# A change to a kernel

A Trainium2 kernel in Tile. Each change is traced through the code before it is run; then its result is given, and at the end why.

## The inputs

From the reference program:

~~~python
kernel_name = 'mk_recurrent_d1_jaxref_r8_570c44'
def setup_inputs(seed: int=0):
    np.random.seed(seed)
    _w = jnp.asarray
    def _L0_attn_setup():
        import jax, jax.numpy as jnp
        import numpy as np
        BLOCK_H = 32
        BLOCK_W = 32
        N_FEAT = 512
        K_FEAT = 512
        key = jax.random.key(seed)
        k1, k2, k3 = jax.random.split(key, 3)
        data = jax.random.normal(k1, (4, 128, K_FEAT), dtype=jnp.float32)
        weight = jax.random.normal(k2, (N_FEAT, K_FEAT), dtype=jnp.float32) * 0.02
        nb, kb = (N_FEAT // BLOCK_H, K_FEAT // BLOCK_W)
        block_pattern = jax.random.randint(k3, (nb, kb), 0, 2, dtype=jnp.int32)
        mask = jnp.repeat(jnp.repeat(block_pattern, BLOCK_H, axis=0), BLOCK_W, axis=1)
        return {'data': data, 'weight': weight, 'mask': mask}
    _L0_attn_in = _L0_attn_setup()
    def _L0_ffn_setup():
        import jax, jax.numpy as jnp
        import numpy as np
        RMS_EPS = 1e-05
        key = jax.random.key(seed)
        k1, k2, k3, k4 = jax.random.split(key, 4)
        B, S, H, I = (1, 256, 512, 1792)
        x = jax.random.normal(k1, (B, S, H), dtype=jnp.float32)
        ln_w = jnp.ones((H,), dtype=jnp.float32)
        gate_w = jax.random.normal(k2, (I, H), dtype=jnp.float32) * 0.02
        up_w = jax.random.normal(k3, (I, H), dtype=jnp.float32) * 0.02
        down_w = jax.random.normal(k4, (H, I), dtype=jnp.float32) * 0.02
        return {'x': x, 'ln_w': ln_w, 'gate_w': gate_w, 'up_w': up_w, 'down_w': down_w}
    _L0_ffn_in = _L0_ffn_setup()
    _d = {'L0_attn_data': _L0_attn_in['data'], 'L0_attn_weight': _L0_attn_in['weight'], 'L0_attn_mask': _L0_attn_in['mask'], 'L0_ffn_ln_w': _L0_ffn_in['ln_w'], 'L0_ffn_gate_w': _L0_ffn_in['gate_w'], 'L0_ffn_up_w': _L0_ffn_in['up_w'], 'L0_ffn_down_w': _L0_ffn_in['down_w']}
    _x0 = _d['L0_attn_data']
    _d['L0_attn_data'] = jax.random.normal(jax.random.fold_in(jax.random.key(seed), 1), (2, 1024, 512), dtype=_x0.dtype)
    del _x0
    return _d
~~~

## The kernel

This version passes the check below. Parts that the changes do not touch are left out, as marked.

~~~python
from contextlib import ExitStack
import concourse.bass as bass
import concourse.tile as tile
from concourse import mybir
from concourse.masks import make_identity
from concourse._compat import with_exitstack
F32 = mybir.dt.float32
I32 = mybir.dt.int32
AF = mybir.ActivationFunctionType
ALU = mybir.AluOpType
AX = mybir.AxisListType
P = 128
W = 512
# ... lines 14 to 28 left out
):
    nc = tc.nc
    NT, H = x.shape
    KC = H // P
    G = gu.shape[0]
    NTT = NT // W
    TT = W // P
    assert KC == 4 and NTT == 4
    h_dram = tc.dram_tile([7, G, 2, P, W], F32, name="h_dram")
    s_dram = tc.dram_tile([KC, NTT, P, W], F32, name="s_dram")
    rms_dram = tc.dram_tile([NT], F32, name="rms_dram")
    fac_dram = tc.dram_tile([4, 2, W], F32, name="fac_dram")
    acc_dram = tc.dram_tile([G + 1, P, 4, W], F32, name="acc_dram")
    dw_dram = tc.dram_tile([4, P, G, 256], F32, name="dw_dram")
    const = ctx.enter_context(tc.tile_pool(name="const", bufs=1))
    small = ctx.enter_context(tc.tile_pool(name="small", bufs=2))
    big = ctx.enter_context(tc.tile_pool(name="big", bufs=1))
    ps = ctx.enter_context(tc.tile_pool(name="ps", bufs=1, space=bass.MemoryType.PSUM))
    HD = {1: 0, 2: 1, 3: 2, 5: 3, 6: 4, 7: 5, 4: 6}
    events = []
    EARLY = {}
    def at(pos, fn, *args):
        events.append((pos, len(events), fn, args))
    RINGS = (("B1", 7), ("B2", 7), ("B6", 7), ("B5", 7), ("B7", 7), ("B3", 7), ("B4", 7),
             ("acc", 8), ("v5", 9), ("vc", 4), ("s5", 2), ("s2", 2),
             ("a1", 6), ("free", 3), ("q", 5), ("s", 4), ("c1", 4), ("tmp", 6))
    mem = big.tile([P, sum(n for _, n in RINGS), W], F32, tag="mem", name="mem")
    ring, first_slot = {}, {}
    for tag, n in RINGS:
        first_slot[tag] = sum(m for _, m in ring.values())
        ring[tag] = [0, n]
    F = first_slot
    def slot(tag, name=None):
        i, n = ring[tag]
        ring[tag][0] += 1
        return mem[:, first_slot[tag] + i % n, :]
    def slots(i, n):
        return mem[:, i : i + n, :]
    PSB = {"X": 3, "Y": 2, "Z": 1, "V": 2}
    def bank(tag, name):
        return ps.tile([P, W], F32, tag=tag, name=name, bufs=PSB[tag])
    def add(eng, o, a, b, op=ALU.add):
        eng.tensor_tensor(o, a, b, op)
    dve, pool, act = nc.vector, nc.gpsimd, nc.scalar
    lnw_sb = const.tile([P, KC], F32, tag="lnw", name="lnw_sb")
    eps2 = const.tile([P, 1], F32, tag="eps2", name="eps2")
    stat_0 = const.tile([P, 1], F32, tag="stat_0", name="stat_0")
# ... lines 76 to 82 stand in the diff
        make_identity(nc, ident)
        nc.scalar.activation(stat_0, eps2, AF.Sqrt)
        nc.gpsimd.memset(ones, 1.0)
        nc.gpsimd.memset(blockones, 0.0)
        for b in range(P // BLK):
            nc.gpsimd.memset(blockones[b * BLK : (b + 1) * BLK, b * BLK : (b + 1) * BLK], 1.0)
    xt, raw, stat = {}, {}, {}
    agg = small.tile([P, NTT, TT, 2], F32, tag="agg", name="agg", bufs=1)
    fac = small.tile([P, NTT, 2, TT], F32, tag="fac", name="fac", bufs=1)
    rms = small.tile([P, NTT, TT], F32, tag="rms", name="rms", bufs=1)
    def load_x(t, i0=0, i1=TT):
        for i in range(i0, i1):
            xt[t, i] = mem[:, first_slot[("B6", "vc", "v5", "B4")[t]] + i, :]
            nc.sync.dma_start(xt[t, i], x[(t * TT + i) * P : (t * TT + i + 1) * P, :])
    def stats(t, i):
        st = small.tile([P, 6], F32, tag="st", name=f"st_{t}_{i}")
        nc.vector.bn_stats(st, xt[t, i])
        nc.vector.bn_aggr(agg[:, t, i, :], st)
    def factors(t, i=0, n=TT):
        scl, nb = fac[:, t, 0, i : i + n], fac[:, t, 1, i : i + n]
        for k in range(n):
            stat[t, i + k] = (scl[:, k : k + 1], nb[:, k : k + 1])
        rows = slice(i, i + n)
        def last():
            nc.vector.reciprocal(scl, scl)
            nc.vector.scalar_tensor_tensor(nb, agg[:, t, rows, 0], -1.0, scl, ALU.mult, ALU.mult)
        return [lambda: nc.scalar.activation(scl, agg[:, t, rows, 1], AF.Sqrt, bias=eps2, scale=1.0 + EPS), last]
    def normalise(t, i, eng, cols=slice(0, W)):
        scl, nb = stat[t, i]
        v = xt[t, i][:, cols]
        if eng is dve:
            nc.vector.tensor_scalar(v, v, scl, nb, ALU.mult, ALU.add)
# ... lines 115 to 117 left out
    def transpose(t, c, i, tag):
        if (t, c) not in pt:
            pt[t, c] = bank(tag, f"pt_{t}_{c}")
        nc.tensor.transpose(pt[t, c][:, i * P : (i + 1) * P], xt[t, i][:, c * P : (c + 1) * P], ident)
    def evacuate(t, c, eng):
        K, k, Hh, n = c // 2, c % 2, t // 2, t % 2
        tag = {(0, 0): "B1", (1, 0): "B2", (1, 1): "B3"}[K, Hh]
        r = slot("tmp" if (k, n) == (0, 1) else tag, f"raw_{c}_{t}")
        if eng is act:
# ... lines 127 to 130 left out
    def rms_factor():
        def first():
            nc.vector.tensor_scalar_add(rms, agg[:, :, :, 1], EPS)
            nc.vector.reciprocal(rms, rms)
            nc.vector.tensor_mul(rms, agg[:, :, :, 1], rms)
            nc.vector.tensor_scalar_add(rms, rms, EPS)
        return [first, lambda: nc.scalar.activation(rms, rms, AF.Sqrt)]
    def rms_store():
        b = bank("V", "rms_rows")
        nc.tensor.transpose(b[: NTT * TT, :P], rms.rearrange("p t i -> p (t i)"), ident)
        rows = small.tile([NTT * TT, P], F32, tag="rows", name="rms_rows")
        nc.vector.tensor_copy(rows, b[: NTT * TT, :P])
        nc.sync.dma_start(rms_dram.rearrange("(i p) -> i p", p=P), rows)
    rms_bc = {}
    def rms_rows(t):
        rms_bc[t] = mem[:, F["a1"] + t, :]
        nc.sync.dma_start(rms_bc[t], rms_dram[t * W : (t + 1) * W].unsqueeze(0).to_broadcast([P, W]))
    u12, fac_bc = {}, {}
    def load_xt(t, c):
        K, k, n = c // 2, c % 2, t % 2
        v = mem[:, F["v5"] + 4 + 2 * n + k, :] if K == 0 else slot("tmp" if (k, n) == (0, 1) else "B3")
        (u12 if K == 0 else raw)[(k, n) if K == 0 else (c, t)] = v
        nc.sync.dma_start(v, x_t[c, t])
    def fac_rows(t):
        b = bank("V", f"fac_rows_{t}")
        nc.tensor.transpose(b[: 2 * TT, :P], fac[:, t].rearrange("p f i -> p (f i)"), ident)
        rows = small.tile([2 * TT, P], F32, tag="rows", name=f"fac_sb_{t}")
        nc.scalar.copy(rows, b[: 2 * TT, :P])
        nc.sync.dma_start(fac_dram[t].rearrange("f (i p) -> (f i) p", p=P), rows)
        for f in range(2):
            fac_bc[t, f] = mem[:, (F["B6"] - 1 if t > 1 else F["B5"] + 3) + 2 * t + f, :]
            nc.sync.dma_start(fac_bc[t, f], fac_dram[t, f].unsqueeze(0).to_broadcast([P, W]))
    def scale_xt(t, c, f):
        v = u12[c, t % 2] if c < 2 else raw[c, t]
# ... lines 165 to 205 stand in the diff
        if q in (1, 2, 3):
            bblk[q, k, n] = B(*{1: (0, 0), 2: (1, 0), 3: (1, 1)}[q])
            return
        o = mem[:, F["free"], :] if (q, k, n) == (4, 0, 1) else slot("tmp" if (k, n) == (0, 1) else f"B{q}")
        a, b, op = {
            7: lambda: (B(1, 1), u12[k, n], ALU.subtract),
            6: lambda: (bblk[7, k, n], B(0, 0), ALU.add),
            5: lambda: (B(1, 1), bblk[6, k, n], ALU.subtract),
            4: lambda: (B(1, 0), bblk[6, k, n], ALU.subtract),
        }[q]()
        if (q, k, n) in held:
            a, b = {7: (a, held[q, k, n]), 6: (a, held[q, k, n]), 5: (held[q, k, n], b)}[q]
        add(eng, o, a, b, op)
        bblk[q, k, n] = o
    held = {}
    def hold(key, v):
        held[key] = bank("V", "held_" + "_".join(map(str, key)))
        nc.scalar.copy(held[key], v())
    def outer_b_held(pos, lag, q, k, n):
        v = {7: lambda: u12[k, n], 6: lambda: raw[k, n], 5: lambda: raw[2 + k, 2 + n]}[q]
        at(pos - lag, hold, (q, k, n), v)
        at(pos, outer_b, q, k, n, dve)
    def inner_b_held(pos, lag, q, m):
        at(pos - lag, hold, (q, m), lambda: bblk[q, *{5: (0, 1), 6: (1, 1)}[m]])
        at(pos, inner_b, q, m, dve)
    def inner_b(q, m, eng):
        b11, b12, b21, b22 = (bblk.get((q, k, n)) for k in (0, 1) for n in (0, 1))
        if q in (1, 2):
            b11, b21, b22 = (raw.get((2 * (q - 1) + k, n)) for k, n in ((0, 0), (1, 0), (1, 1)))
        o = slot(f"B{q}", f"t{q}_{m}")
        if q in (1, 2):
            b12 = pt[1, 2 * (q - 1)]
            if m == 6:
                b22 = pt[1, 2 * (q - 1) + 1]
        a, b = {
            5: lambda: (b12, b11),
            6: lambda: (b22, bop[q, 5]),
            7: lambda: (b22, b12),
            4: lambda: (b21, bop[q, 6]),
        }[m]()
        add(eng, o, held.get((q, m), a), b, ALU.subtract)
        bop[q, m] = o
    def operand(q, m):
        if m in (1, 2, 3):
            k, n = {1: (0, 0), 2: (1, 0), 3: (1, 1)}[m]
            if q in (1, 2, 3):
                K, Hh = {1: (0, 0), 2: (1, 0), 3: (1, 1)}[q]
                return raw[2 * K + k, 2 * Hh + n]
            return bblk[q, k, n]
        return bop[q, m]
    BLOCKS = (6, 5, 7, 3, 4)
    aq, aop, wblk = {}, {}, {}
# ... lines 258 to 264 stand in the diff
            if o is not a:
                nc.scalar.copy(o, a)
            return
        for c in range(2):
            cols, w = slice(c * 256, (c + 1) * 256), lnw_sb[:, 2 * K + c : 2 * K + c + 1]
            if eng is pool:
                nc.gpsimd.tensor_scalar(o[:, cols], a[:, cols], w, None, ALU.mult)
            else:
                nc.scalar.mul(o[:, cols], a[:, cols], w)
    def scale_a(g, K, eng=act):
        scaled(aq[g, 0, K], aq[g, 0, K], g, K, eng)
    def load_block(g):
        i, _ = w_slots(g)
        wblk[g] = [mem[:, i + k, :] for k in range(5)]
        for k, (R, K) in ((1, (1, 0)), (4, (1, 1)), (0, (0, 0)), (3, (0, 1))):
            nc.sync.dma_start(wblk[g][k], gu[g, R, K] if g < G else wm[R, K])
    def outer_a(g):
        b = wblk[g]
        v = {}
        def in_bank(k, K):
            v[k] = bank("V", f"a{k}_{g}")
            scaled(v[k], b[k], g, K)
        return [lambda: scaled(b[2], b[1], g, 0), lambda: scaled(b[4], b[4], g, 1), lambda: in_bank(1, 0),
                lambda: in_bank(0, 0), lambda: add(dve, b[1], v[1], b[4]),
                lambda: add(dve, b[2], v[0], b[2], ALU.subtract), lambda: add(dve, b[0], b[1], v[0], ALU.subtract),
                lambda: in_bank(3, 1), lambda: add(dve, b[3], v[3], b[0], ALU.subtract)]
    mrows = {}
    def load_mask(R, K):
        mrows[R, K] = mem[:, F["q"] + 2 * R + K, :].bitcast(I32)
        nc.sync.dma_start(mrows[R, K], mask[R, K])
    mask_sums = small.tile([P, 4, 16], F32, tag="mask_sums", name="mask_sums", bufs=1)
    def mask_rows(R, K):
        nc.vector.tensor_reduce(mask_sums[:, 2 * R + K, :], mrows[R, K].rearrange("p (b j) -> p b j", j=BLK), AX.X, ALU.add)
    def mask_blocks():
        pm = bank("V", "pm")
        nc.tensor.matmul(pm[:, :64], blockones, mask_sums.rearrange("p a b -> p (a b)"), start=True, stop=True)
        nc.vector.tensor_scalar(keep.rearrange("p a b -> p (a b)"), pm[:, :64], 0.0, None, ALU.is_gt)
    def mask_a(v, R, K):
        v = v.rearrange("p (b j) -> p b j", j=BLK)
        k = keep[:, 2 * R + K, :].unsqueeze(2).to_broadcast([P, 16, BLK])
        nc.gpsimd.tensor_tensor(v, v, k, ALU.mult)
# ... lines 306 to 311 stand in the diff
        a11, a21, a12, a22 = (a[:, :, k * P : (k + 1) * P] for k in range(4))
        s1, s2, s3, s4 = (s[:, :, k * P : (k + 1) * P] for k in range(4))
        for k in range(n):
            aop[g, qs[k0 + k]] = {1: a11[:, k], 2: a12[:, k], 3: s4[:, k], 4: a22[:, k],
                                  5: s1[:, k], 6: s2[:, k], 7: s3[:, k]}
        return [lambda: add(pool, s1, a21, a22), lambda: add(pool, s2, s1, a11, ALU.subtract),
                lambda: add(pool, s4, a12, s2, ALU.subtract), lambda: add(pool, s3, a11, a21, ALU.subtract)]
    def weights(g, q, m):
        if q < 3 and m in (1, 2, 4):
            return aq[g, 0, q - 1][:, {1: 0, 2: 2, 4: 3}[m] * P :][:, :P]
# ... lines 322 to 339 stand in the diff
                    add(dve, st["s1"], st["x"], prior(0))
        def snap(key, name, i):
            s = st[name] = slot(name, f"{name}_{j}")
            if prior is None:
                nc.scalar.copy(s, st[key])
            else:
                add(dve, s, st[key], prior(i))
        def total(key, name, i):
            if key == "z" and not seeded:
                name = "s1"
            if name:
                add(dve, dest(i), st[key], st[name])
            elif prior is None:
                nc.scalar.copy(dest(i), st[key])
            else:
                add(dve, dest(i), st[key], prior(i))
        at(EARLY.get((j, 0), 7 * j + 1), seed)
        for off, m, tag, first, snapshot, out in (
            (0, 1, "X", True, None, None),
            (2, 5, "Y", True, ("s5", 3), None),
            (3, 2, "Z", True, None, (None, 0)),
            (4, 6, "X", False, ("s2", 1), None),
            (6, 3, "Y", False, None, ("s2", 1)),
            (8, 7, "X", False, None, ("s5", 3)),
            (12, 4, "X", False, None, (None, 2)),
# ... lines 365 to 371 stand in the diff
            elif out:
                pos += 2.3 if prior is None and m == 2 and seeded else 1
                if m == 2:
                    pos = EARLY.get((j, "z"), pos)
                pos = EARLY.get((j, m, "out"), pos)
                at(pos, total, key, *out)
                after(out[1], pos)
    def group(g, where):
        def tiles(i):
            return lambda k: mem[:, i + k, :]
        acc, v5, c1 = tiles(F["acc"] + 4 * (g % 2)), tiles(F["v5"] + 4 * (g % 2)), tiles(F["c1"] if g % 2 else F["vc"])
        vc = tiles(F["tmp"] + 2 if g % 2 else F["vc"])
        h11 = tiles(F["a1"])
        acc_1 = acc
        if g == 0:
            acc_1 = tiles(F["B3"] + 3)
# ... lines 388 to 399 stand in the diff
            nc.scalar.activation(gate[key], t(), AF.Silu)
        hs, hpos = {}, {}
        def h_out(key, a, b, n):
            nc.vector.tensor_mul(a(), gate[key], b())
            hs[key] = a()
            q = {(0, 0): 1, (1, 0): 2, (1, 1): 3}.get(key[:2])
            if q:
                nc.sync.dma_start(h_dram[HD[q], g, n], a())
        def done(R, Hh, tiles):
            ready = {}
            def after(i, pos):
                r, n = divmod(i, 2)
                if g == G:
                    at(pos + 1, lambda: nc.sync.dma_start(s_dram[2 * R + r, 2 * Hh + n], tiles(i)))
                    return
# ... lines 415 to 421 stand in the diff
            return after
        def summed(dst, src, into, then=None, engines=(pool,) * 4):
            def after(i, pos):
                at(pos + 1.2, lambda: add(engines[i], into(i), dst(i), src(i)))
                if then:
                    then(i, pos + 3.2)
            return after
        nothing = lambda i, pos: None
        setup = {
            1: (None, acc_1, nothing),
            2: (acc_1, c1, done(0, 0, c1)),
            6: (acc, acc, nothing),
            5: (None, v5, summed(v5, acc, vc)),
            7: (acc, acc, summed(v5, acc, v5, done(1, 1, v5), (dve, dve, pool, pool) if g < G else (pool,) * 4)),
            3: (vc, vc, done(0, 1, vc)),
            4: (acc, acc, done(1, 0, acc)),
        }
        for q in setup:
            instance(where[g, q], g, q, *setup[q])
        def h_sum(q, n, tile_of, a, b):
            o = hs[q, n] = tile_of()
            add(pool, o, hs[a + (n,)], hs[b + (n,)], ALU.subtract)
# ... lines 444 to 450 stand in the diff
                nc.sync.dma_start(slots(F["a1"], 2), h_dram[HD[1], g].rearrange("n p w -> p n w"))
                hs.update({(0, 0, n): h11(n) for n in range(2)})
            at(rest + 24, again)
            pos = 0
            for n in (1, 0):
                for q, t, i, a, b in ((5, vc, n + 2, (0, 1), (0, 0)), (7, v5, n + 2, (1, 1), (0, 1)),
                                      (6, vc, n, (1, 1), (5,))):
                    pos = max(pos, hpos[0, 1, n], hpos[1, 1, n]) + 1.45
                    at(pos, h_sum, q, n, lambda t=t, i=i: t(i), a, b)
            for n in (1, 0):
                pos = max(pos, hpos[1, 0, n]) + 1.45
                at(pos, h_sum, 4, n, lambda n=n: acc(n + 2), (1, 0), (6,))
    K3 = G // 2
    assert G == 2 * K3 + 1
    dq, ds, dh, dt = {}, {}, {}, {}
    def quad_d(i):
        return slots(i, 4).rearrange("p s w -> p (s w)")[:, : G * 256].rearrange("p (f w) -> p f w", w=256)
    def load_d(q, i):
        dq[q] = quad_d(i)
        src = {1: (0, 0), 2: (0, 1), 4: (1, 1)}.get(q)
        nc.sync.dma_start(dq[q], down[src] if src else dw_dram[(6, 3, 7, 5).index(q)])
    def outer_d(f):
        a = slots(F["a1"] + 2, 2).rearrange("p s w -> p (s w)").rearrange("p (b w) -> p b w", w=256)
        o = mem[:, F["v5"] + 8, :].rearrange("p (b w) -> p b w", w=256)
        (a11, a12, a21, a22), (s3, s1) = (a[:, b] for b in range(4)), (o[:, b] for b in range(2))
        def load():
            for b in range(4):
                nc.sync.dma_start(a[:, b], down[b // 2, b % 2, :, f])
        def store():
            nc.sync.dma_start(dw_dram[0:2, :, f].rearrange("b p w -> p b w"), a[:, 0:2])
            nc.sync.dma_start(dw_dram[2:4, :, f].rearrange("b p w -> p b w"), o)
        v = {}
        def in_bank():
            v[0] = bank("V", f"down_{f}").rearrange("p (b w) -> p b w", w=256)
            nc.scalar.copy(v[0], a[:, 0::2])
        return [load, in_bank, lambda: add(dve, s3, v[0][:, 0], a21, ALU.subtract), lambda: add(dve, s1, v[0][:, 1], a22),
                lambda: add(dve, a11, s1, v[0][:, 0], ALU.subtract), lambda: add(pool, a12, a12, a11, ALU.subtract), store]
    def inner_d(q, i):
# ... lines 489 to 491 left out
        return [lambda: add(pool, s[:, 0], a21, a22), lambda: add(pool, s[:, 1], s[:, 0], a11, ALU.subtract),
                lambda: add(pool, s[:, 2], a12, s[:, 1], ALU.subtract), lambda: add(pool, s[:, 3], a11, a21, ALU.subtract)]
    def load_h(q, i, part):
        n, f0, f1 = part
        if n == 0 and f0 == 0:
            dh[q] = slots(i, 2 * G).rearrange("p (n f) w -> p n f w", n=2)
        nc.sync.dma_start(dh[q][:, n, f0:f1, :], h_dram[HD[q], f0:f1, n].rearrange("f p w -> p f w"))
    def inner_h(q, m, i):
# ... lines 500 to 503 left out
        add(dve, t, a, b, ALU.subtract)
    def first_h(q, k, i5, i7):
        st = {}
        def in_bank():
            st[0] = bank("V", f"h_{k}")
            nc.scalar.copy(st[0], dh[q][:, 1, k, :])
        def sums():
            for m, i in ((5, i5), (7, i7)):
                dt.setdefault((q, m), slots(i, K3))
            add(dve, dt[q, 5][:, k, :], st[0], dh[q][:, 0, k, :], ALU.subtract)
            add(dve, dt[q, 7][:, k, :], dh[q][:, 1, K3 + k, :], st[0], ALU.subtract)
        return in_bank, sums
    fin, at_later = {}, []
    def load_final(R, Hh, i, slot_s, slot_x):
        r, n = divmod(i, 2)
        t, m = 2 * Hh + n, 2 * R + r
        fin[m, t] = mem[:, slot_s, :], mem[:, slot_x, :]
        nc.sync.dma_start(fin[m, t][0], s_dram[m, t])
        s_tile = fin[m, t][0]
        at_later.append(lambda: nc.gpsimd.tensor_tensor(s_tile, s_tile, rms_bc[t], ALU.mult))
        nc.sync.dma_start(fin[m, t][1], x_t[m, t])
    def finish(R, Hh, i, y, pos, eng, part=slice(0, W), source=None):
# ... lines 526 to 528 left out
        def silu():
            b[0] = bank("V", f"silu_{m}_{t}")
            nc.scalar.activation(b[0][:, part], y[:, part] if source is None else source(), AF.Silu)
        def last():
            add(eng, y[:, part], y[:, part], fin[m, t][1][:, part])
            nc.sync.dma_start(out_t[m * P : (m + 1) * P, t * W : (t + 1) * W][:, part], y[:, part])
# ... lines 535 to 537 left out
    def down_instance(o, q, where_, prior, dest, after):
        st = {}
        def mm(k, key, w, b, first):
            if first and key not in st:
                st[key] = bank(key[0].upper(), f"d{key}_{q}")
            nc.tensor.matmul(st[key], w(), b(), start=first and key != "z", stop=True, skip_group_check=True)
        last_set, parts = q == DOWN[-1], (slice(0, W // 2), slice(W // 2, 3 * W // 4), slice(3 * W // 4, W))
        def last_four(products):
            four = [(lambda k=k: ds[q][4][:, k, :], lambda k=k: dt[q, 4][:, k, :]) for k in range(K3)]
            four.append((lambda: dq[q][:, G - 1, P :], lambda: dh[q][:, 0, G - 1, :]))
            for part in parts:
                for w, b in four:
                    def one(w=w, b=b, part=part):
                        nc.tensor.matmul(st[part.start][:, part], w(), b()[:, part], start=False, stop=True,
                                         skip_group_check=True)
                    products.append((one, (part.stop - part.start) / W))
        def base_of_last():
            for part, tag in zip(parts, "XXY"):
                st[part.start] = bank(tag, f"part_{part.start}")
                add(dve, st[part.start][:, part], st["x"][:, part], prior(2)[:, part])
        products = []
        for m, key in ((1, "x"), (5, "y"), (6, "x"), (2, "z"), (None, "z"), (None, "v"), (7, "x"), (3, "y"), (None, "y"),
                       (4, "x"), (None, "x")):
            if m is None:
                r, n = {"z": (0, 0), "v": (1, 1), "y": (0, 1), "x": (1, 0)}[key]
                products.append((key, lambda r=r: dq[q][:, G - 1, r * P : (r + 1) * P],
                                 lambda n=n: dh[q][:, n, G - 1, :], key == "v"))
# ... lines 565 to 574 left out
        for k, p in enumerate(products):
            if callable(p[0]):
                at(pos, p[0])
                pos += p[1]
            else:
                at(where_(k), mm, k, *p)
        def seed():
            st["z"] = bank("Z", f"dz_{q}")
            nc.scalar.copy(st["z"], st["x"])
        def snap(key, name, i):
            s = st[name] = slot(name)
            if prior is None:
                nc.scalar.copy(s, st[key])
            else:
                add(dve, s, st[key], prior(i))
        def total(key, i, name):
            if name:
                add(dve, dest(i), st[key], st[name])
            elif prior is None:
                nc.scalar.copy(dest(i), st[key])
            else:
                add(dve, dest(i), st[key], prior(i))
        at(where_(3), seed)
        at(where_(6), snap, "y", "s5", 3)
        at(where_(9), snap, "x", "s2", 1)
        at(where_(14), lambda: add(dve, st["s5"], st["v"], st["s5"]))
        for k, key, i, name in ((13, "z", 0, None), (17, "x", 3, "s5"), (21, "y", 1, "s2"), (25, "x", 2, None)):
            if last_set and k == 25:
                break
            at(where_(k), total, key, i, name)
            after(i, where_(k))
        if last_set:
            at(where_(17) + 0.1, base_of_last)
# ... lines 608 to 649 stand in the diff
    def warm(n, b):
# ... lines 651 to 688 stand in the diff
        at(pos + S, inner_b, q, m, eng)
    for q in (1, 2):
# ... lines 691 to 711 stand in the diff
                              (63.7, 0.9, 6, 1, 0), (68.4, 1.0, 5, 0, 0), (69.5, 1.3, 5, 1, 0)):
        outer_b_held(pos, lag, q, k, n)
    for k in (0, 1):
        for n in (0, 1):
            at(73, outer_b, 3, k, n, None)
    for q, p in ((6, 68), (5, 75), (4, 81), (7, 96), (3, 118)):
        for off, m in ((0, 5), (3, 6)):
            if q in (7, 3):
                at(p + off, inner_b, q, m, dve)
            else:
                inner_b_held(p + off, 0.9, q, m)
        for off, m in ((5.5, 7), (7.5, 4)):
            at(p + off, inner_b, q, m, pool)
    todo = {}
    for g in range(G + 1):
        p, rest = 7 * where[g, 1], 7 * where[g, BLOCKS[0]]
        for K in range(2):
            if g > 2:
# ... lines 730 to 742 stand in the diff
                todo[g, k] = fn
        at(rest - 20, block_sums)
        if g == G:
            for k, (R, K) in ((1, (1, 0)), (4, (1, 1)), (0, (0, 0)), (3, (0, 1))):
                at(rest - 20.5, lambda k=k, R=R, K=K: mask_a(wblk[G][k], R, K))
        for k, off in enumerate((-19.9, -19.3, -18.1, -17, -15.95, -15.94, -15.93, -15.3, -13.95)):
            at(rest + off, lambda g=g, k=k: todo[g, k]())
        plan(rest - 13, 2.5, inner_a(g, 2, 0, 5))
    for f in range(G):
        for off, fn in zip((8, 24.6, 26.05, 26.06, 26.07, 27.5, 30), outer_d(f)):
            at(7 * where[f, BLOCKS[0]] + off, fn)
    for i, (R, K) in enumerate(QUADS):
        at(15 + 1.2 * i, load_mask, R, K)
        at((70.2, 72.2, 74.6, 77.2)[i], mask_rows, R, K)
    at(79.5, mask_blocks)
    at(120, rms_store)
    for t in range(NTT):
        at(END + 13, rms_rows, t)
    for g in range(G + 1):
        group(g, where)
    taken = {p for p, _, fn, _ in events if fn.__name__ == "mm"}
    free = [p for p in range(END, END + 25 * 7 + 20) if p not in taken]
    DOWN = (1, 2, 6, 5, 7, 3, 4)
    def D(o):
        return lambda k: free[25 * o + k] if 25 * o + k < 25 * len(DOWN) else free[25 * o + k - 1] + 1
    H0, H1 = F["B1"], F["B6"]
    TS = [F["B7"] + K3 * k for k in range(5)]
    first_t = {5: F["q"] - 1, 7: F["vc"], 6: F["a1"], 4: TS[1]}
    b11, b12, b21, b22, e0, e1 = (0, 0, K3), (1, 0, K3), (0, K3, 2 * K3), (1, K3, 2 * K3), (0, G - 1, G), (1, G - 1, G)
    QD, later = (F["a1"] + 4, F["acc"], F["s"] + 5), {}
    for o, q in enumerate(DOWN):
        if o == 0:
            parts = [(p, 7 * where[min(k, 4) + 1, 6] + 11) for k, p in enumerate((b11, b12, b22, b21, e0, e1))]
        elif o == 1:
# ... lines 777 to 782 left out
        for k, m in enumerate((5, 6, 7, 4)):
            if o:
                at(D(o - 1)((3, 8, 12, 18)[k]) + 0.3, inner_h, q, m, TS[(4 * o + k + 3) % 5])
            elif m in (6, 4):
# ... lines 787 to 793 left out
        def weight_sums(q=q, i=F["q"] + 2 - 3 * (o % 2), o=o):
            for k, fn in enumerate(inner_d(q, i)):
                later[o, k] = fn
# ... lines 797 to 801 left out
    YACC, YV5, YC = F["v5"], F["v5"] + 4, F["vc"]
    yacc, yv5, yc = (lambda i, f=f: mem[:, f + i, :] for f in (YACC, YV5, YC))
    fin_slots = tuple(range(F["acc"] + 4, F["acc"] + 8)), tuple(range(F["tmp"] + 2, F["tmp"] + 6))
    for (R, Hh), pos in (((0, 0), [D(0)(16)] * 4), ((1, 1), [D(2)(8)] * 4),
                         ((0, 1), [D(4)(20), D(4)(24), D(5)(3), D(5)(7)]),
                         ((1, 0), [D(5)(18), D(5)(22), D(6)(1), D(6)(5)])):
        for i, p in zip((0, 3, 1, 2), pos):
            at(p, load_final, R, Hh, i, fin_slots[0][i], fin_slots[1][i])
            at(p + 9, lambda: at_later.pop(0)())
    def finishing(R, Hh, y, lag, eng):
        return lambda i, pos: finish(R, Hh, i, y(i), pos + lag, eng)
    def y_sum(into, lag, then=None):
        def after(i, pos):
            at(pos + 1.2, lambda: add(pool, into(i), yv5(i), yacc(i)))
# ... lines 816 to 827 left out
    for o, q in enumerate(DOWN):
        down_instance(o, q, D(o), *setup[q])
    with tc.manual_schedule():
        for _, _, fn, args in sorted(events, key=lambda e: e[:2]):
            fn(*args)
def kernel(**inputs):
# ... lines 834 to 839 left out
    B, S, H = x.shape
    KC = H // P
    G = a("L0_ffn_gate_w").shape[0] // P // 2
    def quads(m):
        return m.reshape(2, 2, P, 2, 2, P).transpose(0, 3, 5, 4, 1, 2).reshape(2, 2, P, 4 * P)
    def gate_up(m):
        return m.reshape(2, G, P, 2, 2, P).transpose(1, 0, 3, 5, 4, 2)[:, :, :, :, :, None, :]
    gu = np.concatenate([gate_up(a("L0_ffn_gate_w")), gate_up(a("L0_ffn_up_w"))], axis=5)
    down = a("L0_ffn_down_w").reshape(2, 2, P, 2, G, P)
    laid = {
        "x": x.reshape(B * S, H),
        "x_t": x.reshape(-1, W, KC, P).transpose(2, 0, 3, 1),
        "ln_w": a("L0_ffn_ln_w").reshape(KC, P).T,
        "gu": gu.reshape(G, 2, 2, P, 4 * P),
        "wm": quads(a("L0_attn_weight")),
        "mask": quads(a("L0_attn_mask")),
        "down": down.transpose(0, 3, 5, 4, 1, 2).reshape(2, 2, P, G, 2 * P),
# ... lines 857 to 859 left out
    for name, m in laid.items():
# ... lines 861 to 865 left out
    args.append(nc.dram_tensor("out_0", (H, B * S), F32, kind="ExternalOutput").ap())
# ... lines 867 to 869 left out
    return r.results[0]["out_0"].T.reshape(B, S, H)
~~~

## The check

Each version is built for the chip and then run in the instruction-level simulator with its race detector on. The run must end, and the outputs must be finite and agree with the reference within bounds. A version can fail by a data race, a semaphore race, a deadlock, NaN or inf, wrong values, a read of memory that it has not written, or a refusal by the build. The simulator fills memory that was never written with NaN and refuses most reads of bytes that still belong to an earlier tile. Tile gives a tile its slot at its first write; tiles of one tag take their slots in the order in which the code first writes them, while other ready work may be reordered; a deadlock over slots is found when the kernel is built.

## Change 1, to the kernel above

~~~diff
--- before.py
+++ after.py
@@ -76,7 +76,7 @@
     ident = const.tile([P, P], F32, tag="ident", name="ident")
     blockones = const.tile([P, P], F32, tag="blockones", name="blockones")
     ones = const.tile([P, 1], F32, tag="ones", name="ones")
-    rowsum = const.tile([P, 2, 2], F32, tag="rowsum", name="rowsum")
+    rowsum = const.tile([P, 2], F32, tag="rowsum", name="rowsum")
     keep = const.tile([P, 4, 16], F32, tag="keep", name="keep")
     def constants():
         nc.gpsimd.memset(eps2, EPS * EPS)
@@ -165,41 +165,33 @@
         add(pool, v, v, fac_bc[t, f], (ALU.mult, ALU.add)[f])
     rx, rop, rheld = {}, {}, {}
     def load_rx(c, t):
-        i = {0: F["B5"] + 3, 1: F["B5"] + 5, 2: F["B5"], 3: F["B7"]}[c] + t
-        rx[c, t] = mem[:, i, :]
+        rx[c, t] = mem[:, (F["B5"], F["B5"] + 1, F["B5"] + 2, F["B7"])[2 * c + t], :]
         nc.sync.dma_start(rx[c, t], x_t[c, t])
-        if (c % 2, t) != (0, 1):
-            rop[c // 2 + 1, {(0, 0): 1, (1, 0): 2, (1, 1): 3}[c % 2, t]] = rx[c, t]
+        if (c, t) != (0, 1):
+            rop[{(0, 0): 1, (1, 0): 2, (1, 1): 3}[c, t]] = rx[c, t]
     def rhold(c):
         rheld[c] = bank("V", f"rx_{c}")
         nc.scalar.copy(rheld[c], rx[c, 1])
-    def raw_b(q, m, eng):
-        c = 2 * (q - 1)
-        i = ("t5", "t6", "t7", "t4").index(f"t{m}") + 4 * (q - 1)
-        o = rop[q, m] = mem[:, (F["B5"] + 2, *range(F["B7"] + 2, F["B7"] + 7), F["free"], F["free"] + 1)[i], :]
-        if eng is dve:
-            a, b = (rheld[c], rx[c, 0]) if m == 5 else (rheld[c + 1], rop[q, 5])
-        else:
-            a, b = (rx[c + 1, 1], rx[c, 1]) if m == 7 else (rx[c + 1, 0], rop[q, 6])
+    def raw_b(m, eng):
+        o = rop[m] = mem[:, F["B7"] + m - 3 if m > 4 else F["B7"] + 1, :]
+        a, b = {5: lambda: (rheld[0], rx[0, 0]), 6: lambda: (rheld[1], rop[5]), 7: lambda: (rx[1, 1], rx[0, 1]),
+                4: lambda: (rx[1, 0], rop[6])}[m]()
         add(eng, o, a, b, ALU.subtract)
-    def row_sums(K):
-        b = bank("V", f"row_sums_{K}")
+    def row_sums():
+        b = bank("V", "row_sums")
         for r in range(2):
             for c in range(2):
-                nc.tensor.matmul(b[:, r : r + 1], aq[0, 0, K][:, (2 * c + r) * P :][:, :P], ones, start=c == 0, stop=c == 1,
+                nc.tensor.matmul(b[:, r : r + 1], aq[0, 0, 0][:, (2 * c + r) * P :][:, :P], ones, start=c == 0, stop=c == 1,
                                  skip_group_check=True)
-        if K == 0:
-            nc.vector.tensor_copy(rowsum[:, 0, :], b[:, 0:2])
-        else:
-            nc.vector.tensor_tensor(rowsum[:, 1, :], b[:, 0:2], rowsum[:, 0, :], ALU.add)
+        nc.vector.tensor_copy(rowsum, b[:, 0:2])
     fac_held = {}
     def hold_fac(n):
         fac_held[n] = bank("V", f"fac_{n}")
         nc.scalar.copy(fac_held[n], fac_bc[n, 1])
     def mend_scale(v, n):
         add(pool, v, v, fac_bc[n, 0], ALU.mult)
-    def mend_shift(v, k, r, n):
-        nc.vector.scalar_tensor_tensor(v, fac_held[n], rowsum[:, k, r : r + 1], v, ALU.mult, ALU.add)
+    def mend_shift(v, r, n):
+        nc.vector.scalar_tensor_tensor(v, fac_held[n], rowsum[:, r : r + 1], v, ALU.mult, ALU.add)
     bblk, bop = {}, {}
     def outer_b(q, k, n, eng):
         B = lambda K, H_: raw[2 * K + k, 2 * H_ + n]
@@ -258,7 +250,7 @@
     def w_slots(g):
         return (F["s"], F["s"] + 5) if g % 2 else (F["q"], F["a1"] + 4)
     def load_a(g, K):
-        aq[g, 0, K] = mem[:, F["a1"] + 2 * (g % 3) + K, :]
+        aq[g, 0, K] = mem[:, F["B7"] + 6 if (g, K) == (0, 1) else F["a1"] + 2 * (g % 3) + K, :]
         nc.sync.dma_start(aq[g, 0, K], gu[g, 0, K] if g < G else wm[0, K])
     def scaled(o, a, g, K, eng=act):
         if g == G:
@@ -306,6 +298,8 @@
     def inner_a(g, part, k0=0, n=2):
         if part == 1:
             i, si, qs = F["a1"] + 2 * (g % 3), F["s"] + 2 * (g % 2), (1, 2)
+            if (g, k0) == (0, 1):
+                i, si = F["B7"] + 5, F["B7"] + 4
         else:
             i, si, qs = *w_slots(g), BLOCKS
         a, s = slots(i + k0, n), slots(si + k0, n)
@@ -322,18 +316,18 @@
         return aop[g, q][m]
     def instance(j, g, q, prior, dest, after):
         st = {}
-        seeded = j > 3
+        seeded = j > 2
         def mm(m, tag, key, first):
             if first and key not in st:
-                st[key] = bank("Y" if key == "z" and j in (1, 3) else tag, f"{key}_{j}")
-            nc.tensor.matmul(st[key], weights(g, q, m), rop[q, m] if j < 2 else operand(q, m), start=first and not (key == "z" and seeded),
+                st[key] = bank("Y" if key == "z" and j == 2 else tag, f"{key}_{j}")
+            nc.tensor.matmul(st[key], weights(g, q, m), rop[m] if j == 0 else operand(q, m), start=first and not (key == "z" and seeded),
                              stop=True, skip_group_check=True)
         def seed():
             if seeded:
                 st["z"] = bank("Z", f"z_{j}")
                 nc.scalar.copy(st["z"], st["x"])
             else:
-                st["s1"] = slot("s2" if j % 2 else "s5", f"s1_{j}")
+                st["s1"] = slot("s2" if j == 2 else "s5", f"s1_{j}")
                 if prior is None:
                     nc.scalar.copy(st["s1"], st["x"])
                 else:
@@ -365,7 +359,7 @@
         ):
             key, pos = tag.lower(), 7 * j + off
             at(EARLY.get((j, m), pos), mm, m, tag, key, first)
-            if j < 2:
+            if j < 1:
                 pos = EARLY[j, m]
             if snapshot:
                 at(EARLY.get((j, m, "out"), pos + 1), snap, key, *snapshot)
@@ -388,12 +382,9 @@
             c1 = lambda i: mem[:, F["free"] + 2 if i == 3 else F["B4"] + 4 + i, :]
             for n in range(2):
                 for r in range(2):
-                    at(23.6 + 1.2 * (2 * n + r), lambda n=n, r=r: mend_scale(c1(2 * r + n), n))
-                    at(29 + 0.5 * (2 * n + r), lambda n=n, r=r: mend_scale(acc_1(2 * r + n), n))
-                    at((36.5, 41)[n] + 1.8 * r, lambda n=n, r=r: mend_shift(c1(2 * r + n), 1, r, n))
-                    at((46.1, 50.2)[n] + (2, 2.4)[n] * r, lambda n=n, r=r: mend_shift(acc_1(2 * r + n), 0, r, n))
-                at((35.5, 40)[n], hold_fac, n)
-                at((45, 49.2)[n], hold_fac, n)
+                    at(20.2 + 1.5 * (2 * n + r), lambda n=n, r=r: mend_scale(acc_1(2 * r + n), n))
+                    at((28, 31)[n] + 1.5 * r, lambda n=n, r=r: mend_shift(acc_1(2 * r + n), r, n))
+                at((27, 30.2)[n], hold_fac, n)
         gate = {}
         def silu(key, t):
             gate[key] = bank("V", f"gate_{g}_{key[2]}")
@@ -415,7 +406,7 @@
                 ready[i] = pos
                 if n in ready and n + 2 in ready:
                     key = (R, Hh, n)
-                    p = max(ready[n] + 1.2, ready[n + 2] - 0.5, SILU if g else (39.5, 43.8)[n])
+                    p = max(ready[n] + 1.2, ready[n + 2] - 0.5, SILU)
                     at(p, silu, key, lambda: tiles(n))
                     hpos[key] = max(p, ready[n + 2]) + (3.9 if key == (1, 1, 0) else 1.3)
                     at(hpos[key], h_out, key, lambda: tiles(n), lambda: tiles(n + 2), n)
@@ -444,7 +435,7 @@
             nc.sync.dma_start(h_dram[HD[q], g, n], o)
         sums, rest = slots(F["acc"] + 4 * (g % 2), 4), 7 * where[g, BLOCKS[0]]
         stored = sums if g else slots(F["B3"] + 3, 4)
-        at(7 * where[g, 1] + 15 if g else 55, lambda: nc.sync.dma_start(acc_dram[g], stored))
+        at(7 * where[g, 1] + 15 if g else 53, lambda: nc.sync.dma_start(acc_dram[g], stored))
         at(rest - (14 if g else 6), lambda: nc.sync.dma_start(sums, acc_dram[g]))
         if g < G:
             def again():
@@ -608,42 +599,35 @@
             for part, pos in zip(parts, (where_(23), where_(24), where_(25))):
                 finish(1, 0, 2, yacc(2), pos, dve, part, lambda part=part: st[part.start][:, part])
     QUADS = ((0, 0), (1, 0), (0, 1), (1, 1))
-    order = [(g, q) for g in range(G + 1) for q in (1, 2)]
+    order = [(0, 1), (1, 1), (1, 2), (2, 1), (2, 2), (0, 2)] + [(g, q) for g in range(3, G + 1) for q in (1, 2)]
     order += [(g, q) for g in range(G + 1) for q in BLOCKS]
     where = {gq: j for j, gq in enumerate(order)}
     N = len(order)
     END = 7 * N
     T = lambda us: (us - 14.0) / 0.86
-    S = 14
-    for j, todo in enumerate((
-        {1: 4.9, 2: 5.8, 5: 6.7, 6: 7.6, 3: 8.5, 7: 9.4, 4: 11.1, 0: 6.6, (5, "out"): 7.7, (6, "out"): 8.5, (2, "out"): 9.3,
-         (3, "out"): 10.0, (7, "out"): 10.5, (4, "out"): 12.0},
-        {1: 10.2, 2: 12.0, 5: 12.9, 6: 13.8, 3: 14.7, 7: 15.6, 4: 18.0, 0: 11.1, (5, "out"): 13.6, (6, "out"): 14.7,
-         (2, "out"): 20.4, (3, "out"): 20.3, (7, "out"): 16.4, (4, "out"): 18.9})):
-        for m, us in todo.items():
-            EARLY[(j, *m) if isinstance(m, tuple) else (j, m)] = T(us)
-    EARLY.update({(2, 1): T(10.4) + S, (2, 2): T(11.3) + S, (3, 1): T(12.1) + S, (3, 2): T(13.0) + S, (2, 0): T(11.5) + S,
-                  (3, 0): 4.3 + S, (2, "z"): 2.2 + S, (3, "z"): 4.5 + S})
-    SILU = 26.2
+    S = 7
+    for m, us in {1: 4.9, 2: 5.8, 5: 6.7, 6: 7.6, 3: 8.5, 7: 9.4, 4: 11.1, 0: 6.6, (5, "out"): 7.7, (6, "out"): 8.5,
+                  (2, "out"): 13.6, (3, "out"): 18.4, (7, "out"): 10.5, (4, "out"): 14.2}.items():
+        EARLY[(0, *m) if isinstance(m, tuple) else (0, m)] = T(us)
+    EARLY.update({(1, 1): T(10.4) + S, (1, 2): T(11.3) + S, (2, 1): T(12.1) + S, (2, 2): T(13.0) + S, (1, 0): T(11.5) + S,
+                  (2, 0): 4.3 + S, (1, "z"): 2.2 + S, (2, "z"): 4.5 + S})
+    SILU = 28.6
     at(T(-10), constants)
     at(T(-10), lambda: nc.scalar.dma_start(lnw_sb, ln_w))
     at(T(-10), load_a, 0, 0)
     for c, t in ((0, 0), (1, 0), (0, 1), (1, 1)):
         at(T(-10), load_rx, c, t)
     at(T(-10), lambda: nc.gpsimd.tensor_copy(mem[:, F["B6"], 0:1], aq[0, 0, 0][:, 0:1]))
-    at(T(-10), load_x, 0, 0, 2)
-    at(T(-10), load_a, 0, 1)
-    at(T(-10), load_rx, 2, 0)
-    at(T(-10), load_x, 0, 2, 4)
-    for c, t in ((3, 0), (2, 1), (3, 1)):
-        at(T(-10), load_rx, c, t)
+    at(T(-10), load_x, 0)
+    at(T(-10), load_x, 1, 0, 2)
     at(T(-10), load_a, 1, 0)
-    at(T(-10), load_x, 1)
+    at(T(-10), load_x, 1, 2, 4)
     at(T(-10), load_a, 1, 1)
-    at(T(8.0), load_x, 3)
     for K in range(2):
         at(T(8.0), load_a, 2, K)
+    at(T(8.0), load_x, 3)
     at(T(8.0), load_x, 2)
+    at(T(8.0), load_a, 0, 1)
     def plan(pos, step, todo):
         for i, fn in enumerate(todo):
             at(pos + step * i, fn)
@@ -651,38 +635,36 @@
         for _ in range(n):
             nc.tensor.matmul(b[:, :P], ident, ident, start=True, stop=True, skip_group_check=True)
     at(T(1.4), lambda: warm(8, bank("V", "idle")))
-    for us, fn in zip((9.3, 12.7), factors(0, 0, 2)):
+    for us, fn in zip((9.6, 10.1), factors(0, 0, 2)):
         at(T(us), fn)
-    for us, fn in zip((15.0, 15.6), factors(0, 2, 2)):
+    for us, fn in zip((11.0, 12.2), factors(0, 2, 2)):
         at(T(us), fn)
-    for t, p, step in ((1, T(19.7), 0), (3, 23.9, 0.6), (2, 36.3, 1.2)):
+    for t, p, step in ((1, T(17.6), 0), (3, 28.0, 0.1), (2, 38.5, 1.2)):
         plan(p, step, factors(t))
-    for us, i, h in ((12.8, 0, 0), (12.85, 0, 1), (12.9, 1, 0), (12.95, 1, 1), (15.7, 2, 0), (15.75, 3, 0), (15.8, 2, 1), (15.85, 3, 1)):
-        at(T(us), normalise, 0, i, act, slice(h * W // 2, (h + 1) * W // 2))
+    for us, i, h in ((10.6, 0, 0), (10.7, 1, 0), (11.1, 0, 1), (12.3, 2, 0), (12.4, 1, 1), (12.5, 2, 1), (12.6, 3, 0), (12.7, 3, 1)):
+        at(T(us), normalise, 0, i, dve if i == 3 else act, slice(h * W // 2, (h + 1) * W // 2))
     for i in range(TT):
         half = act if i < 2 else dve
-        at(T((7.6, 8.4, 13.3, 14.9)[i]), stats, 0, i)
-        at(T((17.1, 17.4, 18.2, 19.0)[i]), stats, 1, i)
+        at(T((7.6, 8.4, 9.6, 10.4)[i]), stats, 0, i)
+        at(T(14.0 + 0.82 * i), stats, 1, i)
         for h, cols in enumerate((slice(0, W // 2), slice(W // 2, W))):
             at(T(13.45 + 0.9 * h + 0.4 * (i % 2)) + S, normalise, 1, i, half, cols)
         for c in range(KC):
-            at(T(16.6 if c < 2 else 18.05) + 0.1 * c + 0.01 * i, transpose, 0, c, (0, 1, 3, 2)[i], "VVXV"[c])
+            at(T(13.0) + 0.1 * c + 0.01 * i, transpose, 0, c, (0, 1, 3, 2)[i], "VVXX"[c])
             at((T(14.35), T(14.8), T(15.25), 4.1)[c] + 0.06 * i + S, transpose, 1, c, (2, 3, 0, 1)[i], "XVVV"[c])
     at(T(3.6), scale_a, 0, 0)
-    at(T(9.1), scale_a, 0, 1)
-    at(T(14.0), scale_a, 1, 0, pool)
-    at(T(17.0), scale_a, 1, 1, pool)
-    for us, c in ((5.6, 0), (6.3, 1), (11.0, 2), (11.5, 3)):
+    at(T(12.0), scale_a, 1, 0, pool)
+    at(T(15.0), scale_a, 1, 1, pool)
+    at(24.4, scale_a, 0, 1)
+    for us, c in ((5.6, 0), (6.3, 1)):
         at(T(us), rhold, c)
-    for us, q, m, eng in ((6.1, 1, 5, dve), (6.8, 1, 6, dve), (7.0, 1, 7, pool), (8.9, 1, 4, pool), (11.9, 2, 5, dve),
-                          (12.5, 2, 6, dve), (13.3, 2, 7, pool), (15.1, 2, 4, pool)):
-        at(T(us), raw_b, q, m, eng)
-    at(T(4.8), row_sums, 0)
-    at(T(10.1), row_sums, 1)
-    at(5.4, fac_rows, 0)
-    at(16.5, fac_rows, 1)
+    for us, m, eng in ((6.1, 5, dve), (6.8, 6, dve), (7.0, 7, pool), (8.9, 4, pool)):
+        at(T(us), raw_b, m, eng)
+    at(T(4.8), row_sums)
+    at(8.6, fac_rows, 0)
+    at(9.6, fac_rows, 1)
     for c in range(KC):
-        at(T(17.2) + 0.1 * c if c < 2 else 5.1 + 0.12 * (c - 2), evacuate, 0, c, act)
+        at(T(14.4) + 0.1 * c, evacuate, 0, c, act)
         at((5.6, 2.09, 6.0, 5.05)[c] + S, evacuate, 1, c, act)
     for pos, q, m, eng in ((1.1, 1, 5, dve), (1.87, 1, 6, dve), (2.56, 1, 7, dve), (3.95, 2, 5, dve), (2.7, 1, 4, pool),
                            (5.06, 2, 6, dve), (10.05, 2, 7, dve), (5.07, 2, 4, pool)):
@@ -691,21 +673,23 @@
         for k in (0, 1):
             for n in (0, 1):
                 at(8 + S, outer_b, q, k, n, None)
+    at(5.1 + S, scale_a, 2, 0)
+    at(5.2 + S, scale_a, 2, 1)
     for i in range(TT):
-        at(17.5 + 1.7 * i, stats, 3, i)
-        at(23.5 + 2.8 * i, stats, 2, i)
+        at(20 + 2.3 * i, stats, 3, i)
+        at(29.5 + 2.6 * i, stats, 2, i)
     plan(111.5, 1.2, rms_factor())
     for k, (t, c) in enumerate((t, c) for t in (3, 2) for c in (0, 2, 1, 3)):
         at(21.0 + 1.5 * k, load_xt, t, c)
-    at(28.6, fac_rows, 3)
+    at(32.5, fac_rows, 3)
     at(44.6, fac_rows, 2)
-    for n, p0 in ((1, 33), (0, 51)):
+    for n, p0 in ((1, 34.5), (0, 51)):
         t = 2 + n
         for off, c, f in ((0, 0, 0), (1.5, 2, 0), (3, 1, 0), (4.5, 3, 0), (9 if n else 11.8, 2, 1), (10.5 if n else 13, 3, 1)):
             at(p0 + off, scale_xt, t, c, f)
     for k in (0, 1):
-        at(38.5 + 1.5 * k, outer_b, 7, k, 1, pool)
-        at(44.5 + 1.5 * k, outer_b, 6, k, 1, pool)
+        at(40 + 1.5 * k, outer_b, 7, k, 1, pool)
+        at(46.5 + 1.5 * k, outer_b, 6, k, 1, pool)
         at(61 + k, outer_b, 4, k, 1, pool)
         at(67 + 1.3 * k, outer_b, 4, k, 0, pool)
     for pos, lag, q, k, n in ((53.3, 0.9, 5, 0, 1), (55.2, 0.9, 5, 1, 1), (59.5, 0.9, 7, 0, 0), (60.8, 0.9, 6, 0, 0), (62.6, 0.9, 7, 1, 0),
@@ -730,13 +714,13 @@
                 at(p - 22, load_a, g, K)
             if g == G:
                 at(p - (10.4, 7.3)[K], lambda K=K: mask_a(aq[G, 0, K], 0, K))
-            elif g > 1:
+            elif g > 2:
                 at(p - (10.4, 7.3)[K], scale_a, g, K)
         if g > 1:
             plan(p - 7, 1, inner_a(g, 1))
         else:
-            plan(T((4.6, 16.9)[g]), 0, inner_a(g, 1, 0, 1))
-            plan((T(10.2), 16.75)[g], 0, inner_a(g, 1, 1, 1))
+            plan(T((4.6, 14.9)[g]), 0, inner_a(g, 1, 0, 1))
+            plan((27, 2.75 + S)[g], 0, inner_a(g, 1, 1, 1))
         at(rest - 29, load_block, g)
         def block_sums(g=g):
             for k, fn in enumerate(outer_a(g)):
~~~

### Trace

1. The diff, hunk by hunk.
 - `rowsum` shrinks to [P, 2].
 - `load_rx`, `raw_b`, `row_sums` and `mend_shift` now cover K=0 only, in B5 and B7 slots.
 - `load_a` puts (0,1) at `F["B7"] + 6`, and `inner_a` takes B7+5 and B7+4 as its bases for (0,1), to which `k0` = 1 is added.
 - `seeded` becomes j > 2, `z` takes tag Y at j == 2, and s1 takes s2 at j == 2.
 - The branch `pos = EARLY[j, m]` applies to j < 1 only.
 - `mend_*`, `hold_fac`, the silu position and the `acc_dram` store move.
 - `order` puts (0,2) at j=5.
 - S goes from 14 to 7, with new EARLY, load, normalise, transpose, `fac_rows`, evacuate and stats positions, affecting tags X, Y, Z and V.

2. Slots. The ring starts are B1 0, B2 7, B6 14, B5 21, B7 28, B3 35, B4 42, acc 49, v5 57, vc 66, s5 70, s2 72, a1 74, free 80, q 83, s 88, c1 92, tmp 96. rx(0,0), rx(0,1), rx(1,0), rx(1,1) are 21, 22, 23, 28. `raw_b` writes m=4 to 29 and m=5, 6, 7 to 30, 31, 32. `fac_bc` for t=0, 1 is 24..27. No two overlap.

3. Weights for (0,2). `aq[0,0,1]` is slot 34. `inner_a(0,1,1,1)` reads `slots(33+1, n)`; with `n` = 1 that is slot 34, and its sums go to 33. The load is at T(8.0) = -7, the scale at 24.4, the sums at 27, and the first product of j=5 at 35. B7 ring writes start near 41.5 at slot 28 and reach 33 and 34 only with `inner_b(7, ...)` near 96. The last product of j=5 is at 47. This closes.

4. Do the a1 slots clash under the new order? g=3 is j=6, so its load is at 42-22 = 20 into 74 and 75. Slot 74 held g=0, K=0, whose last use is m=4 at T(11.1). g=4 is at j=8: the load is at 34 into 76 and 77, after j=2 ends at 26. g=2 has its scales at 12.1 and 12.2 and its sums at 14, with j=3 at 21. No clash.

5. s5 and s2 rings. s5 allocations are s1_0 (70, -8.6), s5_0 (71, -7.3), s1_1 (70, 4.09), s5_1 (71, 10), s5_2 (70, 17). s1_0 is last read at T(13.6) = -0.47, s5_0 at -4.07, and s1_1 at 9.2. s2 allocations are s2_0 (72), s1_2 (73, 11.3), s2_1 (72, 12), s2_2 (73, 19). s2_0 is last read at T(18.4) = 5.1, s1_2 at 11.5, and s2_1 at 14. Each reuse comes after the last read.

6. Is the arithmetic of g=0 kept? Product (0,1) runs on unnormalised x, and its four tiles at B3+3.. are scaled from 20.2 and shifted at 28, 29.5, 31, 32.5 with the K=0 row sums. (0,2) then runs on normalised `raw` and `bop[2, m]` with these tiles as prior, from 36. Only the K=0 part needs mending, so the values agree.

7. Factor order. `factors(0,0,2)` at T(9.6) and T(10.1) follows stats at T(7.6) and T(8.4), and `factors(0,2,2)` at T(11.0) follows T(9.6) and T(10.4). Normalise of i=0, 1 starts at 10.6 and of i=2, 3 at 12.3, after 12.2. t=1 has stats to T(16.46), factors at T(17.6) = 4.19, and normalise from 6.36. t=3 has stats to 26.9 and factors at 28; t=2 has stats to 37.3 and factors at 38.5. Every read follows its write.

8. X banks (3). x_0 lives from -10.58 to 0.23, pt_0_2 and pt_0_3 from -0.93 and -0.81 to 0.67 and 0.77, x_1 2.81 to 20, x_2 4.79 to 27, pt_1_0 7.41 to 12.6, and x_3 starts at 21. At most three are live.

9. Y (2): y_0 to 5.1, z_2 5.84 to 11.5, y_1 9 to 14, y_2 from 16. Z (1): z_0 to -0.47, z_1 3.86 to 9.2, z_3 from 22 to 26.3, z_4 from 29. Both fit.

10. V banks (2), early. The idle bank, the row sums, rx_0 and rx_1 all have their reads before -7. pt_0_0 and pt_0_1 are written at -1.16 and -1.05 and copied out at 0.47 and 0.57. Both banks are free again after that.

11. V banks from 7. The transposes of t=1 use `(T(14.35), T(14.8), T(15.25), 4.1)[c] + 0.06 * i + S` with tags "XVVV". With S=7, pt_1_1 is first written at 0.93+7 = 7.93 and pt_1_2 at 1.453+7 = 8.453. Readers of pt_1_1 are `inner_b(1, 6)` at 1.87+7 = 8.87, through `b22 = pt[1, 2 * (q - 1) + 1]`, and `evacuate(1, 1)` on ScalarE at 2.09+7 = 9.09. pt_1_2 is read by `inner_b(2, 5)` at 10.95 and by `evacuate(1, 2)` at 13.

12. Does a third V tile come in between? `at(8.6, fac_rows, 0)` runs `b = bank("V", ...)` and a transpose into it. At 8.6 both V banks hold pt_1_1 and pt_1_2, and no read of either has been issued. The transpose has to wait for a release, the earliest being that of pt_1_1 after the event at 9.09.

13. Can that release happen? `fac_rows(0)` next issues `nc.scalar.copy(rows, b[: 2 * TT, :P])` on ScalarE, which needs the transpose. `evacuate(1, 1)` is on ScalarE too (`evacuate, 1, c, act`) and stands behind that copy. The Trainium skill's PSUM page states that the ScalarE queue is strict FIFO. So transpose waits for evacuate, evacuate for copy, and copy for transpose: a cycle. The events are emitted in sorted order under `tc.manual_schedule()`, which is taken here as keeping that order on each engine.

14. Do the old positions have it? There S=14: pt_1_1 at 14.93, pt_1_2 at 15.45, `evacuate(1, 1)` at 16.09, `fac_rows(1)` at 16.5 and `fac_rows(0)` at 5.4. The bank was released before the third request. The new `fac_rows(1)` at 9.6 is also after 9.09; only the 8.6 call lies between 8.453 and 9.09.

15. Remaining V uses: pt_1_3 at 11.1 beside pt_1_2; `hold_fac` at 27 and 30.2 with last reads at 29.5 and 32.5; `fac_rows(3)` at 32.5. Two banks suffice for these.

16. Weighing: data slots, factors and the other banks close. The V request at 8.6 is a cycle on every schedule that keeps the printed order, and a build over slots would report it. The remaining doubt is whether the builder would move the evacuation ahead of the copy. The forecast is a deadlock found at build.

Verdict before the run: it deadlocks (chance of passing: 24 in 100).

### Result

The version deadlocked.

~~~text
DeadlockException: Deadlock detected!
Tile fac_rows_0_281 (needed by I-282, InstMatmult from kernel.py::156) is waiting for a slot of tag 'V' of pool 'ps' (bufs=2); all of that tag's slots are held by pt_1_1_271, pt_1_2_277.
If the tiles on a line above must be live at the same time, raise bufs= for their tag or give some of them another tag.
  line 851, in kernel: with tile.TileContext(nc) as tc:
~~~

## Trying a fix

Steps 11 to 13 found this fault: `fac_rows_0_281` is the third V request at 8.6, while `pt_1_1_271` and `pt_1_2_277` hold both slots. A repair can place it outside that interval. The n=0 `hold_fac` at 27 similarly overlaps two gates at 28.6 and is moved as well.

~~~diff
--- before.py
+++ after.py
@@ -384,6 +384,6 @@
                 for r in range(2):
                     at(20.2 + 1.5 * (2 * n + r), lambda n=n, r=r: mend_scale(acc_1(2 * r + n), n))
-                    at((28, 31)[n] + 1.5 * r, lambda n=n, r=r: mend_shift(acc_1(2 * r + n), r, n))
-                at((27, 30.2)[n], hold_fac, n)
+                    at((26.1, 31)[n] + 1.5 * r, lambda n=n, r=r: mend_shift(acc_1(2 * r + n), r, n))
+                at((25.4, 30.2)[n], hold_fac, n)
         gate = {}
         def silu(key, t):
@@ -662,5 +662,5 @@
         at(T(us), raw_b, m, eng)
     at(T(4.8), row_sums)
-    at(8.6, fac_rows, 0)
+    at(5.4, fac_rows, 0)
     at(9.6, fac_rows, 1)
     for c in range(KC):
~~~

At 5.4 the banks of `pt_0_0` and `pt_0_1` have had their copies at 0.47 and 0.57, and `pt_1_1` starts only at 7.93. The factors of t=0 are complete at T(12.2), and slots 24 and 25 are unused. The moved `hold_fac` ends at 27.6, before the gates at 28.6, and its scaling precedes it. The counted V total stays at two. A second fault in data slots or left-out lines remains possible, but a pass is likely. Chance of passing: 77 in 100.

The patched version passed the check.

The run confirms that the patched version builds and passes the check; it was not run on a chip. The patch cures the fault for the check. It gives up only the new positions of one `fac_rows` and of the n=0 `hold_fac` and shifts, not a product. "similarly overlaps" is true of the bank count, but those gates wait for DVE reads and form no cycle. The need of the `hold_fac` hunk is unproven. By the printed positions another place for `fac_rows` of 0 is between 9.09 and 9.6; that was not run.

## Why change 1 failed

The rule, from the message and the stated Tile behaviour: a third tile of tag V waits for a slot, because `PSB` gives V two banks. The wait becomes a deadlock when every read that would free a slot stands behind work that needs the waiting tile, here on the same engine, though the chain may run over several engines.

The earlier kernel was protected by its positions: its `fac_rows` of 0, at 5.4, came before the transposes of t=1, and its other call came after the ScalarE evacuation at 16.09.

On a chip. The build stops while the instructions are being ordered, so no program exists and nothing reaches a chip.

The trace in hindsight. The forecast of the trace was right, by the right cause. Steps 11 to 13 decided it.

Step 8, "from -0.93 and -0.81": the values are T(13.0)+0.2 = -0.96 and -0.86. Step 10, "-1.16 and -1.05": the second is -1.06. Neither changes a bank count. Step 6, "from 36": the products of j=5 begin at 35, and its seed at 36 copies `st["x"]` without the prior tiles, which are first read by the snapshot at 38; all of this is after the last shift at 32.5. Step 15, "Remaining V uses", omits the gate banks of g=1: `SILU` puts both at 28.6, while fac_0 is held from 27 to 29.5. That wait ends with the DVE reads of fac_0 and makes no cycle; the patched version removes the overlap all the same.

Step 11 omits `inner_b` (2, 7), which reads pt_1_2 at 17.05. Step 13 took emission order as kept per engine; the deadlock agrees with that and settles the doubt of step 16.

To carry over. When a change shifts a hand-placed schedule by a constant but places some calls by absolute position, list the live PSUM tiles of each tag at every such call. Where the tag is full, check whether the releasing read stands behind the blocked work, on the same engine or through a chain of waits over several.
